# A change to a kernel

A Trainium2 kernel in Tile for eight cores. Each change is traced through the code before it is run; then its result is given, and at the end why.

## The inputs

From the reference program:

~~~python
kernel_name = 'mk_hybrid_d1_jaxref_r8_9d45ff'
~~~

The reference program's inputs, by name, type and shape, before any split over the cores:

~~~text
L0_attn_a_x: bfloat16 [8, 256, 128]
L0_attn_a_norm_scale: bfloat16 [128]
L0_attn_a_in_w: bfloat16 [128, 512]
L0_attn_a_in_b: bfloat16 [512]
L0_attn_a_conv_w: bfloat16 [4, 256]
L0_attn_a_conv_b: bfloat16 [256]
L0_attn_a_xproj_w: bfloat16 [256, 96]
L0_attn_a_dt_w: bfloat16 [64, 256]
L0_attn_a_dt_b: bfloat16 [256]
L0_attn_a_A_log: bfloat16 [256, 16]
L0_attn_a_D: bfloat16 [256]
L0_attn_a_out_w: bfloat16 [256, 128]
L0_attn_a_out_b: bfloat16 [128]
L0_attn_b_W_uv: bfloat16 [128, 640]
L0_attn_b_b_uv: bfloat16 [640]
L0_attn_b_gamma: bfloat16 [2, 128]
L0_attn_b_beta: bfloat16 [2, 128]
L0_attn_b_W_out: bfloat16 [256, 128]
L0_attn_b_b_out: bfloat16 [128]
L0_ffn_router_w: bfloat16 [128, 8]
L0_ffn_w_gate: bfloat16 [8, 128, 352]
L0_ffn_w_up: bfloat16 [8, 128, 352]
L0_ffn_w_down: bfloat16 [8, 352, 128]
~~~

## The kernel

This version passes the check below. Parts that the changes do not touch are left out, as marked.

~~~python
import concourse.bass as bass
import concourse.tile as tile
from concourse import mybir
F32 = mybir.dt.float32
BF = mybir.dt.bfloat16
ACT = mybir.ActivationFunctionType
ALU = mybir.AluOpType
P = 128
T = 256
H = 128
I = 256
N = 16
R = 64
K = 4
E = 8
INTER = 352
NT = E * INTER // P
SILU_SET = "silu_and_others"
EXP_SET = "natural_log_exp_and_others"
def input_shard_spec():
    return {"L0_attn_a_x": (("core_a", "core_b", "hbm"), None, None)}
def mixed_tiles():
    res = []
    for e in range(1, E):
        if (e * INTER) % P:
            res.append(((e * INTER) // P, e, (e * INTER) % P))
    return res
PE, AE, DVE, POOL, HW = "PE", "ACT", "DVE", "POOL", "HW"
class Root:
    def __init__(self, shape, tile=None, bank=False):
        self.shape, self.tile, self.is_bank = list(shape), tile, bank
        self.hist, self.last_mm, self.users, self.slot = [], None, [], None
class Lazy:
    def __init__(self, root, chain=(), box=None):
        self.root, self.chain, self.box = root, chain, box
    def __getitem__(self, idx):
        box = self.box
        if box is None:
            tup = idx if isinstance(idx, tuple) else (idx,)
            box = []
            for k, n in enumerate(self.root.shape):
                s = tup[k] if k < len(tup) else slice(None)
                box.append(s.indices(n)[:2] if isinstance(s, slice) else (s, s + 1))
        return Lazy(self.root, self.chain + ((None, idx, None),), box)
    def _call(self, name, *a, **kw):
        return Lazy(self.root, self.chain + ((name, a, kw),), self.box)
    def rearrange(self, *a, **kw):
        return self._call("rearrange", *a, **kw)
    def unsqueeze(self, *a):
        return self._call("unsqueeze", *a)
    def broadcast_to(self, *a):
        return self._call("broadcast_to", *a)
    def real(self, tile=None):
        o = self.root.tile if tile is None else tile
        for name, a, kw in self.chain:
            o = o[a] if name is None else getattr(o, name)(*a, **kw)
        return o
class Op:
    __slots__ = ("i", "eng", "fn", "kw", "dur", "lat", "preds", "succs", "banks", "first", "start", "xfer", "prio", "tag")
class EngineProxy:
    def __init__(self, plan, eng, real):
        self._plan, self._eng, self._real = plan, eng, real
    def __getattr__(self, name):
        def record(*args, **kw):
            for key, a in zip(("out", "value"), args):
                kw[key] = a
            return self._plan.add(self._eng, name, getattr(self._real, name), kw)
        return record
def overlap(a, b):
    return all(x[0] < y[1] and y[0] < x[1] for x, y in zip(a, b))
def covers(a, b):
    return all(x[0] <= y[0] and y[1] <= x[1] for x, y in zip(a, b))
class Plan:
    LAT = {PE: 190, AE: 150, DVE: 140, POOL: 130}
    SELF = {PE: 0, AE: 140, DVE: 125, POOL: 60}
    CAP = {"A": 3, "B": 2, "ACC": 3, "T": 3}
    def __init__(self, nc, banks):
        self.nc, self.banks, self.ops = nc, banks, []
        self.table = Root([1])
        self.vector = EngineProxy(self, DVE, nc.vector)
        self.gpsimd = EngineProxy(self, POOL, nc.gpsimd)
        self.scalar = EngineProxy(self, AE, nc.scalar)
        self.tensor = EngineProxy(self, PE, nc.tensor)
        self.sync = EngineProxy(self, HW, nc.sync)
    def bank(self, cls):
        r = Root([128, 512], bank=True)
        r.cls = cls
        return Lazy(r)
    def add(self, eng, name, fn, kw):
        op = Op()
        op.i, op.eng, op.fn, op.kw, op.tag = len(self.ops), eng, fn, kw, name
        op.preds, op.succs, op.banks, op.first, op.xfer, op.start = {}, [], [], None, 0, None
        reads, writes = [], []
        for k, v in kw.items():
            if isinstance(v, Lazy):
                (writes if k == "out" else reads).append(v)
        if name == "preload_act_table_set":
            writes.append(Lazy(self.table)[:])
        elif name == "activation" and kw["func"].name not in ("Copy", "Identity", "Relu", "Square"):
            reads.append(Lazy(self.table)[:])
        if name == "dma_start":
            op.eng = POOL if eng == POOL else HW
        self.estimate(op, name, kw)
        for v in reads:
            for o, box, w in v.root.hist:
                if w and overlap(box, v.box):
                    self.edge(o, op)
        for v in writes:
            for o, box, w in v.root.hist:
                if overlap(box, v.box):
                    self.edge(o, op)
            if eng == PE:
                if v.root.last_mm is not None:
                    self.edge(v.root.last_mm, op)
                v.root.last_mm = op
        for v in reads:
            v.root.hist.append((op, v.box, False))
        for v in writes:
            v.root.hist = [h for h in v.root.hist if h[0] is op or not covers(v.box, h[1])]
            v.root.hist.append((op, v.box, True))
        for v in reads + writes:
            r = v.root
            if r.is_bank and r not in op.banks:
                op.banks.append(r)
                if not r.users:
                    op.first = r
                r.users.append(op)
        self.ops.append(op)
        return op
    def edge(self, a, b):
        if a is not b:
            b.preds[a] = True
    def latency(self, a, b):
        if a.tag == "dma_start":
            return a.lat
        return self.SELF[a.eng] if a.eng == b.eng else self.LAT[a.eng]
    def shape(self, v):
        return v.real(self.banks[0] if v.root.is_bank else None)
    def estimate(self, op, name, kw):
        eng = op.eng
        op.lat = 0
        lazies = {k: v for k, v in kw.items() if isinstance(v, Lazy)}
        key = "in_" if name in ("bn_stats", "max") else "out"
        n = 1
        if key in lazies:
            for d in list(self.shape(lazies[key]).shape)[1:]:
                n *= d
        wide = any(v.root.is_bank or self.shape(v).dtype == mybir.dt.float32
                   for k, v in lazies.items() if not k.startswith("scalar"))
        psum = any(v.root.is_bank for v in lazies.values())
        ptr = sum(1 for k in ("scalar1", "scalar2", "scalar", "scale", "bias") if isinstance(kw.get(k), Lazy))
        if name == "dma_start":
            op.dur = 510 if eng == POOL else 377
            ap = self.shape(kw["out"])
            per = n * 2
            op.xfer = per * ap.shape[0] / 340 * (1.9 if ap.shape[-1] < 256 else 1.0)
            op.lat = 1550 + op.xfer
        elif eng == PE:
            f32 = self.shape(kw["lhsT"]).dtype == mybir.dt.float32
            op.dur = 4 * n * 0.45 + 230 if f32 else max(18, n * 0.47 + 3)
        elif name == "preload_act_table_set":
            op.dur = 1283
        elif eng == AE:
            op.dur = (51 if psum else 93) + n / 1.2 + 40 * ptr
        elif eng == DVE:
            rate = {"tensor_tensor": 1.04 if wide else 0.52, "scalar_tensor_tensor": 1.04,
                    "tensor_tensor_scan": 2.08, "memset": 0.6, "bn_stats": 1.04, "max": 0.5}.get(
                        name, 1.04 if psum else 0.52 if wide else 0.26)
            op.dur = 66 + n * rate + 60 * ptr
        else:
            pw = kw.get("op") == ALU.pow
            op.dur = 505 if pw else 125 + 0.89 * n if name == "affine_select" else 30 + 0.84 * n if name == "memset" else \
                110 + 0.8 * n + 60 * ptr
    def schedule(self, begin):
        ops = self.ops
        for o in ops:
            o.succs = []
        for o in ops:
            for p in o.preds:
                p.succs.append(o)
        for o in reversed(ops):
            o.prio = o.dur + max((self.latency(o, s) + s.prio for s in o.succs), default=0)
        best = None
        for _ in range(6):
            end, order = self.forward(begin)
            if end is not None and (best is None or end < best[0]):
                best = (end, order, {o: o.start for o in ops}, {r: r.slot for r in self.roots()})
            if end is None:
                break
            self.backward()
        self.length = best[0]
        for o in ops:
            o.start = best[2][o]
        for r, s in best[3].items():
            r.slot = s
        return best[1]
    def roots(self):
        seen = {}
        for o in self.ops:
            for r in o.banks:
                seen[r] = True
        return list(seen)
    def forward(self, begin):
        free = dict(begin)
        left = {o: len(o.preds) for o in self.ops}
        ready = {o: 0 for o in self.ops}
        cand = {e: [] for e in free}
        for o in self.ops:
            if not left[o]:
                cand[o.eng].append(o)
        slots = [0] * len(self.banks)
        used = {c: 0 for c in self.CAP}
        remaining = {r: len(r.users) for r in self.roots()}
        owner = [None] * len(self.banks)
        order, dma_free, end = [], 0, 0
        while len(order) < len(self.ops):
            pick = None
            for e, cs in cand.items():
                if not cs:
                    continue
                if e == HW:
                    o = min(cs, key=lambda o: o.i)
                    t = max(free[e], ready[o])
                    key = (t, 0, o.i)
                    if pick is None or key < pick[0]:
                        pick = (key, o, t)
                    continue
                avail = [slots[k] for k in range(len(slots)) if owner[k] is None]
                opts = []
                for o in cs:
                    r = ready[o]
                    if o.first is not None:
                        if not avail or used[o.first.cls] >= self.CAP[o.first.cls]:
                            continue
                        r = max(r, min(avail))
                    opts.append((max(free[e], r), o))
                if not opts:
                    continue
                t0 = min(t for t, _ in opts)
                t, o = max(((t, o) for t, o in opts if t <= t0 + 60), key=lambda x: (x[1].prio - (x[0] - t0), -x[1].i))
                key = (t, -o.prio, o.i)
                if pick is None or key < pick[0]:
                    pick = (key, o, t)
            if pick is None:
                return None, None
            _, o, t = pick
            o.start = t
            free[o.eng] = t + o.dur
            end = max(end, t + o.dur)
            cand[o.eng].remove(o)
            order.append(o)
            if o.first is not None:
                k = min((k for k in range(len(slots)) if owner[k] is None), key=lambda k: slots[k])
                owner[k], o.first.slot = o.first, k
                used[o.first.cls] += 1
            for r in o.banks:
                remaining[r] -= 1
                slots[r.slot] = max(slots[r.slot], t + o.dur + 120)
                if not remaining[r]:
                    owner[r.slot] = None
                    used[r.cls] -= 1
            extra = 0
            if o.tag == "dma_start":
                dma_free = max(dma_free, t + o.dur + 650) + o.xfer
                extra = dma_free + 900
            for s in o.succs:
                left[s] -= 1
                ready[s] = max(ready[s], extra or t + o.dur + self.latency(o, s))
                if not left[s]:
                    cand[s.eng].append(s)
        return end, order
    def backward(self):
        fin = {o: o.start + o.dur for o in self.ops}
        left = {o: len(o.succs) for o in self.ops}
        ready = {o: 0 for o in self.ops}
        free, cand = {}, {}
        for o in self.ops:
            free.setdefault(o.eng, 0)
            cand.setdefault(o.eng, [])
            if not left[o]:
                cand[o.eng].append(o)
        done, res = 0, {}
        while done < len(self.ops):
            pick = None
            for e, cs in cand.items():
                if not cs:
                    continue
                t0 = max(free[e], min(ready[o] for o in cs))
                o = max((o for o in cs if ready[o] <= t0), key=lambda o: (fin[o], o.i))
                if pick is None or t0 < pick[0]:
                    pick = (t0, o)
            t, o = pick
            cand[o.eng].remove(o)
            free[o.eng] = t + o.dur
            res[o] = t + o.dur
            done += 1
            for p in o.preds:
                left[p] -= 1
                ready[p] = max(ready[p], t + o.dur + self.latency(p, o))
                if not left[p]:
                    cand[p.eng].append(p)
        for o in self.ops:
            o.prio = res[o]
    def issue(self, begin, fill):
        order = self.schedule(begin)
        busy = [[] for _ in self.banks]
        for r in self.roots():
            busy[r.slot].append((min(o.start for o in r.users), max(o.start + o.dur for o in r.users) + 150))
        pe_end = begin[PE]
        for o in order:
            if o.eng == PE:
                if o.start - pe_end > 250:
                    for k, bank in enumerate(self.banks):
                        if all(b <= pe_end or a >= o.start for a, b in busy[k]):
                            fill(bank, int((o.start - pe_end) * 0.6 / 107))
                            break
                pe_end = o.start + o.dur
            kw = {k: (v.real(self.banks[v.root.slot] if v.root.is_bank else None) if isinstance(v, Lazy) else v)
                  for k, v in o.kw.items()}
            args = [kw.pop(k) for k in ("out", "value") if k in kw] if o.tag in ("matmul", "memset", "preload_act_table_set") else []
            o.fn(*args, **kw)
class Moe:
    def __init__(self, net, tag, src, dtype):
        self.net, self.tag, self.src = net, tag, src
        self.res = net.t([P, H], dtype, "res_" + tag)
        self.dW = net.t([P, E, P], BF, "dW_" + tag[-1])
        self.xs = net.t([P, E, P], BF, "xs_" + tag[-1])
        self.hd = net.t([P, NT, P], BF, "hid_" + tag[-1])
        self.sg = net.t([P, NT, P], BF, "sg_" + tag[-1])
        self.po, self.pu = None, {}
    def norm(self):
        net, nc, tag = self.net, self.net.nc, self.tag
        self.mv, self.rs = net.stats(self.src[:], tag)
        self.xc = net.t([P, H], F32, "xc_" + tag)
        nc.vector.tensor_scalar(out=self.xc[:], in0=self.src[:], scalar1=self.mv[:, 0:1], scalar2=None, op0=ALU.subtract)
    def evac(self, eng, out, in_):
        if eng is self.net.nc.scalar:
            self.net.act(out, in_, ACT.Copy)
        else:
            eng.tensor_copy(out=out, in_=in_)
    def route(self, eng):
        net = self.net
        xcT = net.t([P, P], F32, "xcT_" + self.tag)
        pt = net.bank("T")
        net.mm(pt[:, :P], self.xc[:], net.identf[:], True, True)
        self.evac(eng, xcT[:], pt[:, :P])
        self.pr = net.bank("ACC")
        net.mm(self.pr[:, :E], xcT[:], net.routerf[:], True, True)
    def scale(self):
        net = self.net
        self.xn = net.t([P, H], BF, "xn_" + self.tag)
        net.nc.vector.tensor_scalar(out=self.xn[:], in0=self.xc[:], scalar1=self.rs[:], scalar2=None, op0=ALU.mult)
    def transpose(self, eng):
        net = self.net
        self.xT = net.t([P, P], BF, "xT_" + self.tag)
        pt = net.bank("T")
        net.mm(pt[:, :P], self.xn[:], net.ident[:], True, True)
        self.evac(eng, self.xT[:], pt[:, :P])
    def top2(self):
        net, nc, tag, pr = self.net, self.net.nc, self.tag, self.pr
        top = net.t([P, 8], F32, "top" + tag)
        nmid = net.t([P, 1], F32, "nmid" + tag)
        self.d = net.t([P, E], F32, "d" + tag)
        self.sel = net.t([P, E], F32, "sel" + tag)
        nc.vector.max(out=top[:], in_=pr[:, :E])
        nc.vector.tensor_scalar(out=nmid[:], in0=top[:, 0:1], scalar1=top[:, 1:2], scalar2=0.5, op0=ALU.add, op1=ALU.mult)
        nc.vector.tensor_scalar(out=self.d[:], in0=pr[:, :E], scalar1=nmid[:], scalar2=None, op0=ALU.subtract)
        nc.vector.tensor_scalar(out=self.sel[:], in0=pr[:, :E], scalar1=top[:, 1:2], scalar2=0.5, op0=ALU.is_ge, op1=ALU.mult)
        net.act(self.d[:], self.d[:], ACT.Tanh, scale=self.rs[:])
    def weights(self):
        net = self.net
        self.we = net.t([P, E], F32, "we" + self.tag)
        net.nc.vector.scalar_tensor_tensor(out=self.we[:], in0=self.d[:], scalar=1.0, in1=self.sel[:], op0=ALU.add, op1=ALU.mult)
    def spread(self):
        for e in range(0, E, 4):
            self.net.diag(self.dW[:, e : e + 4], self.we[:, e : e + 4], 4)
    def experts(self, k):
        net, es = self.net, slice(4 * k, 4 * k + 4)
        pxs = net.bank("T")
        net.mm(pxs[:], self.xn[:], self.dW[:, es].rearrange("p e t -> p (e t)"), True, True)
        net.act(self.xs[:, es].rearrange("p e t -> p (e t)"), pxs[:], ACT.Copy)
    def gate(self, k):
        net, w = self.net, min(4, NT - 4 * k)
        wgf = net.wg[:].rearrange("p e i -> p (e i)")
        pg = net.bank("A")
        for q in range(w):
            net.mm(pg[:, q * P : (q + 1) * P], wgf[:, (4 * k + q) * P : (4 * k + q + 1) * P], self.xT[:], True, True)
        net.act(self.sg[:, 4 * k : 4 * k + w].rearrange("p g t -> p (g t)"), pg[:, : w * P], ACT.Silu)
    def up(self, k):
        net, w = self.net, min(4, NT - 4 * k)
        wuf = net.wu[:].rearrange("p e i -> p (e i)")
        pu = self.pu[k] = net.bank("B")
        for q in range(w):
            gg = 4 * k + q
            o = pu[:, q * P : (q + 1) * P]
            if gg in net.mixed:
                e, _, z = net.mixed[gg]
                net.mm(o, net.wuz[:, z, 0], self.xs[:, e - 1], True, False)
                net.mm(o, net.wuz[:, z, 1], self.xs[:, e], False, True)
            else:
                net.mm(o, wuf[:, gg * P : (gg + 1) * P], self.xs[:, gg * P // INTER], True, True)
    def hid(self, k):
        w = min(4, NT - 4 * k)
        gs = slice(4 * k, 4 * k + w)
        self.net.nc.vector.tensor_tensor(out=self.hd[:, gs].rearrange("p g t -> p (g t)"), in0=self.pu.pop(k)[:, : w * P],
                                         in1=self.sg[:, gs].rearrange("p g t -> p (g t)"), op=ALU.mult)
    def down(self, k):
        net = self.net
        if k == 0:
            self.po = net.bank("ACC")
        for g in range(4 * k, min(4 * k + 4, NT)):
            net.mm(self.po[:, :H], self.hd[:, g], net.wd[:, g], g == 0, g == NT - 1)
    def finish(self):
        self.net.nc.vector.tensor_tensor(out=self.res[:], in0=self.po[:, :H], in1=self.src[:], op=ALU.add)
class Gau:
    def __init__(self, net, s, src):
        self.net, self.s, self.src = net, s, src
        self.tag, self.ts = f"g{s}", slice(s * P, (s + 1) * P)
    def norm(self):
        self.mv, self.rs = self.net.stats(self.src[:], self.tag)
    def scale(self):
        net = self.net
        self.xn = net.t([P, H], BF, "xn_" + self.tag)
        net.nc.vector.tensor_scalar(out=self.xn[:], in0=self.src[:], scalar1=self.mv[:, 0:1], scalar2=self.rs[:],
                                    op0=ALU.subtract, op1=ALU.mult)
    transpose, evac = Moe.transpose, Moe.evac
    def qk(self):
        net, nc, g = self.net, self.net.nc, self.net.gbf
        base = net.t([P, P], BF, "base" + self.tag)
        pb = net.bank("T")
        net.mm(pb[:, :P], net.wuv[:, 512:640], self.xT[:], True, False)
        net.mm(pb[:, :P], net.buv[:, 512:640], net.ones[:, :P], False, True)
        net.act(base[:], pb[:, :P], ACT.Silu)
        nc.vector.tensor_scalar(out=net.kT[:, self.ts], in0=base[:], scalar1=g[:, 1:2], scalar2=g[:, 3:4], op0=ALU.mult, op1=ALU.add)
        nc.vector.tensor_scalar(out=net.qT[:, self.ts], in0=base[:], scalar1=g[:, 0:1], scalar2=g[:, 2:3], op0=ALU.mult, op1=ALU.add)
    def vu(self):
        net = self.net
        pv = net.bank("T")
        net.mm(pv[:, :256], self.xT[:], net.wuv[:, 256:512], True, False)
        net.mm(pv[:, :256], net.ones[:, :P], net.buv[:, 256:512], False, True)
        net.act(net.v[:, self.s], pv[:, :256], ACT.Silu)
        pu = net.bank("T")
        for c in range(2):
            cs = slice(c * P, (c + 1) * P)
            net.mm(pu[:, cs], net.wuv[:, cs], self.xT[:], True, False)
            net.mm(pu[:, cs], net.buv[:, cs], net.ones[:, :P], False, True)
        net.act(net.u[:, :, self.ts], pu[:, :T].rearrange("p (c t) -> p c t", c=2), ACT.Silu)
class Attn:
    def __init__(self, net, s, g):
        self.net, self.s, self.src, self.ts = net, s, g.src, g.ts
        self.res = net.t([P, H], F32, f"x3_{s}")
    def scores(self):
        net, nc = self.net, self.net.nc
        psc = net.bank("B")
        for j in range(2):
            net.mm(psc[:, j * P : (j + 1) * P], net.kT[:, j * P : (j + 1) * P], net.qT[:, self.ts], True, True)
        rl = net.t([P, 2 * P], BF, f"rl{self.s}")
        self.sq = net.t([P, 2, P], BF, f"sq{self.s}")
        if self.s == 0:
            nc.vector.tensor_scalar(out=rl[:], in0=psc[:, :T], scalar1=0.0, scalar2=None, op0=ALU.max)
        else:
            net.act(rl[:], psc[:, :T], ACT.Relu)
        nc.vector.tensor_tensor(out=self.sq[:].rearrange("p j n -> p (j n)"), in0=rl[:], in1=rl[:], op=ALU.mult)
    def apply(self):
        net = self.net
        pa = net.bank("A")
        for c in range(2):
            for j in range(2):
                net.mm(pa[:, c * P : (c + 1) * P], net.v[:, j, c * P : (c + 1) * P], self.sq[:, j], j == 0, j == 1)
        self.ua = net.t([P, 2, P], BF, f"ua{self.s}")
        net.nc.vector.tensor_tensor(out=self.ua[:], in0=pa[:, :T].rearrange("p (c t) -> p c t", c=2),
                                    in1=net.u[:, :, self.ts], op=ALU.mult)
    def out(self):
        net = self.net
        po = net.bank("ACC")
        net.mm(po[:, :H], self.ua[:, 0], net.w_out[:, 0], True, False)
        net.mm(po[:, :H], net.ones[:, :P], net.b_out[:], False, False)
        net.mm(po[:, :H], self.ua[:, 1], net.w_out[:, 1], False, True)
        net.nc.vector.tensor_tensor(out=self.res[:], in0=po[:, :H], in1=self.src[:], op=ALU.add)
class Net:
    def __init__(self, tc, ins, out, sb, ps):
        self.tc, self.ins, self.out, self.sb = tc, ins, out, sb
        self.nc = Plan(tc.nc, [ps.tile([P, 512], F32, name=f"bank{k}") for k in range(8)])
        self.rings = {}
    def t(self, shape, dtype, name, bufs=1):
        ring = self.rings.setdefault(name, [])
        if len(ring) < bufs:
            ring.append(Lazy(Root(shape, self.sb.tile(shape, dtype, name=f"{name}_{len(ring)}"))))
            return ring[-1]
        ring.append(ring.pop(0))
        return ring[-1]
    def bank(self, tag):
        return self.nc.bank(tag)
    def mm(self, out, lhsT, rhs, start, stop):
        return self.nc.tensor.matmul(out, lhsT=lhsT, rhs=rhs, start=start, stop=stop)
    def act(self, out, in_, func, **kw):
        return self.nc.scalar.activation(out=out, in_=in_, func=func, **kw)
    def diag(self, out, col, n):
        self.nc.gpsimd.affine_select(out=out, in_=col.unsqueeze(2).broadcast_to([P, n, P]), pattern=[[0, n], [-1, P]],
                                     base=0, channel_multiplier=1, compare_op=ALU.is_equal, fill=0.0)
    def consts(self):
        nc = self.nc
        self.mask = self.t([P, T], BF, "mask")
        nc.vector.memset(self.mask[:], 1.0)
        for k in range(1, K):
            nc.vector.memset(self.mask[: K - k, k - 1 : k], 0.0)
        self.mhalf = self.t([P, 1], F32, "mhalf")
        nc.vector.memset(self.mhalf[:], -0.5)
        self.xT = self.t([P, K - 1 + T], BF, "xT")
        nc.vector.memset(self.xT[:, : K - 1], 0.0)
        self.aall = self.t([P, 4, 4, 4, P], F32, "aall")
        nc.vector.memset(self.aall[:].rearrange("p a b c t -> p (a b c) t")[:, :, 0:1], 0.0)
    def loads(self):
        nc, i, t = self.nc, self.ins, self.t
        self.ident = self.t([P, P], BF, "ident")
        nc.gpsimd.memset(self.ident[:], 1.0)
        nc.gpsimd.affine_select(out=self.ident[:], in_=self.ident[:], pattern=[[-1, P]], base=0,
                                channel_multiplier=1, compare_op=ALU.is_equal, fill=0.0)
        sp, aq, pq = nc.sync, nc.scalar, nc.gpsimd
        row = lambda ap: ap.rearrange("(o i) -> o i", o=1)
        self.x = [t([P, H], BF, f"x{s}") for s in range(2)]
        self.in_w = t([P, 2 * I], BF, "in_w")
        self.convw_bc = t([P, K, I], BF, "convw_bc")
        self.alog = t([P, 2, N], BF, "alog")
        self.xproj = t([P, 2, R + 2 * N], BF, "xproj")
        self.dt_w = t([R + 2 * N, I], BF, "dt_w")
        self.nscale = t([P, 1], BF, "nscale")
        self.dt_b = t([P, 2], BF, "dt_b")
        self.c5 = t([P, I], BF, "c5")
        self.b5 = t([K, I], BF, "b5")
        nc.vector.memset(self.c5[:], 0.0)
        self.warm = t([P, P], BF, "warm")
        nc.vector.memset(self.warm[:], 1.0)
        self.ones = self.warm
        rows = t([P, I + H + 640 + H], BF, "rows")
        nc.vector.memset(self.dt_w[R:], 0.0)
        nc.vector.memset(rows[:], 0.0)
        self.dcol = t([P, 2], BF, "dcol")
        pq.dma_start(out=self.nscale[:], in_=i["L0_attn_a_norm_scale"][:].rearrange("(p o) -> p o", o=1))
        pq.dma_start(out=self.c5[:K], in_=i["L0_attn_a_conv_w"][:, :])
        pq.dma_start(out=self.b5[:K], in_=i["L0_attn_a_in_b"][:I].partition_broadcast(K))
        pq.dma_start(out=self.c5[K : K + 1], in_=row(i["L0_attn_a_conv_b"][:]))
        self.in_bg, self.out_b = rows[:, :I], rows[:, I : I + H]
        self.buv, self.b_out = rows[:, I + H : I + H + 640], rows[:, I + H + 640 :]
        sp.dma_start(out=self.x[0][:], in_=i["L0_attn_a_x"][0, 0:P, :])
# ... lines 546 to 555 left out
    def late_loads(self):
# ... lines 557 to 568 left out
        for a in range(2):
            es = slice(a * h2, (a + 1) * h2)
            sp.dma_start(out=self.wg[:, es], in_=i["L0_ffn_w_gate"][es].rearrange("e h i -> h e i"))
            sp.dma_start(out=self.wu[:, es], in_=i["L0_ffn_w_up"][es].rearrange("e h i -> h e i"))
        sp.dma_start(out=self.wd[:], in_=i["L0_ffn_w_down"][:, :, :].flatten().rearrange("(n p h) -> p n h", p=P, h=H))
        self.wuv = t([P, 640], BF, "wuv")
        sp.dma_start(out=self.wuv[:], in_=i["L0_attn_b_W_uv"][:, :])
        sp.dma_start(out=self.buv[:1], in_=row(i["L0_attn_b_b_uv"][:]))
        self.gb = t([P, 4], BF, "gb")
        sp.dma_start(out=self.gb[:, 0:2], in_=i["L0_attn_b_gamma"][:, :].rearrange("g p -> p g"), allow_slow_non_contiguous=True)
        sp.dma_start(out=self.gb[:, 2:4], in_=i["L0_attn_b_beta"][:, :].rearrange("g p -> p g"), allow_slow_non_contiguous=True)
        self.w_out = t([P, 2, H], BF, "w_out")
        sp.dma_start(out=self.w_out[:], in_=i["L0_attn_b_W_out"][:, :].rearrange("(c p) h -> p c h", p=P))
        sp.dma_start(out=self.b_out[:1], in_=row(i["L0_attn_b_b_out"][:]))
    def stats(self, src, tag, rms=False):
        nc = self.nc
        st = self.t([P, 6], F32, "st_" + tag)
        mv = self.t([P, 2], F32, "mv_" + tag)
        ve = self.t([P, 1], F32, "ve_" + tag)
        rs = self.t([P, 1], F32, "rs_" + tag)
        nc.vector.bn_stats(out=st[:], in_=src)
        nc.vector.bn_aggr(out=mv[:], in_=st[:])
        if rms:
            nc.vector.tensor_scalar(out=ve[:], in0=mv[:, 1:2], scalar1=1.0 + 1e-6, scalar2=1e-11, op0=ALU.mult, op1=ALU.add)
        else:
            nc.vector.tensor_scalar(out=ve[:], in0=mv[:, 1:2], scalar1=1e-5, scalar2=None, op0=ALU.add)
        nc.gpsimd.tensor_tensor(out=rs[:], in0=ve[:], in1=self.mhalf[:], op=ALU.pow)
        return mv, rs
    def mamba_pre(self):
        nc, t, tc = self.nc, self.t, self.tc
        ident, T3 = self.ident, (lambda ap: ap.rearrange("p (c t) -> p c t", c=2))
        nc.scalar.preload_act_table_set(EXP_SET)
        self.a_neg = t([P, 2, N], F32, "a_neg")
        self.act(self.a_neg[:], self.alog[:], ACT.Exp)
        nc.scalar.preload_act_table_set(SILU_SET)
        nsc = t([P, 1], F32, "nsc")
        wk = t([P, K, I], BF, "wk")
        xn = [t([P, H], BF, f"xn_m{s}") for s in range(2)]
        mv, rs, pt, pc = [None] * 2, [None] * 2, [None] * 2, [None] * 2
        def make_xn(s):
            nc.vector.tensor_scalar(out=xn[s][:], in0=self.x[s][:], scalar1=mv[s][:, 0:1], scalar2=rs[s][:],
                                    op0=ALU.subtract, op1=ALU.mult)
            pt[s] = self.bank("T")
            self.mm(pt[s][:, :P], xn[s][:], ident[:], True, True)
        def make_wk(c):
            cs = slice(c * P, (c + 1) * P)
            nc.vector.tensor_tensor(out=wk[:, :, cs], in0=self.in_w[:, cs].unsqueeze(1).broadcast_to([P, K, P]),
                                    in1=self.convw_bc[:, :, cs], op=ALU.mult)
        def make_xT(s):
            nc.vector.tensor_scalar(out=self.xT[:, K - 1 + s * P : K - 1 + (s + 1) * P], in0=pt[s][:, :P], scalar1=nsc[:],
                                    scalar2=None, op0=ALU.mult)
        def conv_mm(s, c):
            cs = slice(c * P, (c + 1) * P)
            for k in range(K):
                self.mm(pc[s][:, cs], wk[:, k, cs], self.xT[:, s * P + k : s * P + k + P], k == 0, False)
            self.mm(pc[s][:, cs], self.c5[:, cs], self.mask[:, s * P : (s + 1) * P], False, True)
        for s in range(2):
            mv[s], rs[s] = self.stats(self.x[s][:], f"m{s}", rms=True)
            if s == 0:
                nc.vector.tensor_copy(out=nsc[:], in_=self.nscale[:])
        nc.gpsimd.tensor_tensor(out=self.c5[:K], in0=self.c5[:K], in1=self.b5[:], op=ALU.mult)
        px = self.bank("B")
        make_xn(0)
        for c in range(2):
            self.mm(px[: R + 2 * N, c * P : (c + 1) * P], self.xproj[:, c, :], ident[:], True, True)
        make_xT(0)
        make_wk(0)
        pc[0], pc[1] = self.bank("A"), self.bank("A")
        conv_mm(0, 0)
        make_xn(1)
        make_wk(1)
        make_xT(1)
        nc.vector.tensor_scalar(out=self.a_neg[:], in0=self.a_neg[:], scalar1=-1.0, scalar2=None, op0=ALU.mult)
        dtb = t([P, 2], F32, "dtb")
        xpT = t([R + 2 * N, 2, P], BF, "xpT")
# ... lines 644 to 648 left out
        for q in range(4):
            self.diag(self.dA[:, 0, 4 * q : 4 * q + 4], self.a_neg[:, 0, 4 * q : 4 * q + 4], 4)
        pw = self.bank("ACC")
        self.act(xpT[:].rearrange("p c i -> p (c i)"), px[: R + 2 * N, :T], ACT.Copy)
        conv_mm(0, 1)
        self.act(conv[:, :, :P], T3(pc[0][:, :T]), ACT.Silu)
        conv_mm(1, 0)
        conv_mm(1, 1)
        for c in range(2):
            self.mm(pw[:, c * I : (c + 1) * I], xpT[:, c], self.dt_w[:], True, True)
        nc.vector.tensor_copy(out=dtb[:], in_=self.dt_b[:])
        nc.vector.tensor_copy(out=wz[:].rearrange("p c i -> p (c i)"), in_=pw[:])
        self.act(conv[:, :, P:], T3(pc[1][:, :T]), ACT.Silu)
        nc.scalar.preload_act_table_set(EXP_SET)
        self.bc = t([P, 2, 2 * N], F32, "bc")
# ... lines 664 to 668 left out
        def z_mm(s):
            ts = slice(s * P, (s + 1) * P)
            pz[s] = self.bank("ACC")
            for c in range(2):
                cs = slice(c * P, (c + 1) * P)
                for k in range(2):
                    self.mm(pz[s][:, cs], wz[:, k, cs], conv[:, k, ts], k == 0, k == 1)
        def bc_mm(s):
            pb[s] = self.bank("T")
            for c in range(2):
                self.mm(pb[s][:, : 2 * N], conv[:, c, s * P : (s + 1) * P], self.xproj[:, c, R:], c == 0, c == 1)
        def z_min(s, c):
            ts = slice(s * P, (s + 1) * P)
            nc.vector.tensor_scalar(out=zm[:, c, ts], in0=pz[s][:, c * P : (c + 1) * P], scalar1=dtb[:, c : c + 1], scalar2=30.0,
                                    op0=ALU.add, op1=ALU.min)
        def bc_evac(s):
            nc.vector.tensor_copy(out=self.bc[:, s], in_=pb[s][:, : 2 * N])
        def z_exp(s, cr):
            ts = slice(s * P, (s + 1) * P)
            self.act(zm[:, cr, ts], zm[:, cr, ts], ACT.Exp)
        def z_ln(s, cr):
            ts = slice(s * P, (s + 1) * P)
            self.act(zm[:, cr, ts], zm[:, cr, ts], ACT.Ln, bias=1.0)
        def z_delta(s, c):
            ts = slice(s * P, (s + 1) * P)
            nc.vector.scalar_tensor_tensor(out=self.delta[:, c, ts], in0=pz[s][:, c * P : (c + 1) * P], scalar=dtb[:, c : c + 1],
                                           in1=zm[:, c, ts], op0=ALU.add, op1=ALU.max)
            nc.vector.tensor_tensor(out=dx[:, c, ts], in0=self.delta[:, c, ts], in1=conv[:, c, ts], op=ALU.mult)
        def dx_t(s, c, pd):
            self.mm(pd[:, c * P : (c + 1) * P], dx[:, c, s * P : (s + 1) * P], ident[:], True, True)
# ... lines 699 to 759 left out
    def idx(self, j):
        return j // 8, (j // 4) % 2, j % 4
    def expo(self, j):
        s, c, q = self.idx(j)
        pe = self.bank("A")
        for r in range(4):
            self.mm(pe[:, r * P : (r + 1) * P], self.dA[:, c, 4 * q + r], self.delta[:, c, s * P : (s + 1) * P], True, True)
        self.act(self.aall[:, s * 2 + c, q, :, 1:], pe[:].rearrange("p (r t) -> p r t", r=4)[:, :, 1:], ACT.Exp)
    def dbx(self, j):
        s, c, q = self.idx(j)
        pb = self.pb[j] = self.bank("B")
        self.mm(pb[:], self.dxT[:, s, c], self.dB[:, s, 4 * q : 4 * q + 4].rearrange("p n t -> p (n t)"), True, s == 0)
        if s == 1:
            self.mm(pb[:].rearrange("p (r t) -> p r t", r=4)[:, :, 0], self.ident[:], self.ah[:, c, 4 * q : 4 * q + 4], False, True)
    def scan(self, j):
        s, c, q = self.idx(j)
        self.nc.vector.tensor_tensor_scan(
            out=self.h[:, s, c, 4 * q : 4 * q + 4].rearrange("p r t -> p (r t)"),
            data0=self.aall[:, s * 2 + c, q].rearrange("p r t -> p (r t)"),
            data1=self.pb.pop(j)[:], initial=0.0, op0=ALU.mult, op1=ALU.add)
    def carry(self, c):
        self.nc.gpsimd.tensor_tensor(out=self.ah[:, c], in0=self.a0[:, c], in1=self.h[:, 0, c, :, P - 1], op=ALU.mult)
    def tr(self, j):
        s, c, q = self.idx(j)
        ph = self.bank("T")
        for r in range(4):
            self.mm(ph[:, r * P : (r + 1) * P], self.h[:, s, c, 4 * q + r], self.ident[:], True, True)
        hT = self.hT[j] = self.t([P, 4, P], BF, "hT", bufs=10)
        self.act(hT[:].rearrange("p r i -> p (r i)"), ph[:], ACT.Copy)
    def cm(self, j):
        s, c, q = self.idx(j)
        if q == 0:
            self.pys[s, c] = self.bank("ACC")
        hT = self.hT.pop(j)
        for r in range(4):
            self.mm(self.pys[s, c][:, :P], hT[:, r], self.dC[:, s, 4 * q + r], q == 0 and r == 0, q == 3 and r == 3)
        if q == 0:
            self.mm(self.pys[s, c][:, :P], self.dD[:, c], self.conv[:, c, s * P : (s + 1) * P], False, False)
    def ssm_out(self, s, c):
        ts = slice(s * P, (s + 1) * P)
        self.nc.vector.tensor_tensor(out=self.ssm[:, c, ts], in0=self.pys[s, c][:, :P], in1=self.gate[:, c, ts], op=ALU.mult)
    def gates(self):
        for s in range(2):
            pg = self.bank("A")
            for c in range(2):
                cs = slice(c * P, (c + 1) * P)
                self.mm(pg[:, cs], self.in_w[:, I + c * P : I + (c + 1) * P], self.xT[:, K - 1 + s * P : K - 1 + (s + 1) * P], True, False)
                self.mm(pg[:, cs], self.in_bg[:, cs], self.ones[:, :P], False, True)
            self.act(self.gate[:, :, s * P : (s + 1) * P], pg[:, :T].rearrange("p (c t) -> p c t", c=2), ACT.Silu)
    def out_proj(self, s):
        ts = slice(s * P, (s + 1) * P)
        po = self.bank("ACC")
        self.mm(po[:, :H], self.ssm[:, 0, ts], self.out_w[:, 0], True, False)
        self.mm(po[:, :H], self.ones[:, :P], self.out_b[:], False, False)
        self.mm(po[:, :H], self.ssm[:, 1, ts], self.out_w[:, 1], False, True)
        self.nc.vector.tensor_tensor(out=self.x1[s][:], in0=po[:, :H], in1=self.x[s][:], op=ALU.add)
    def pad_up(self):
        nc = self.nc
        self.mixed = {g: (e, sp, k) for k, (g, e, sp) in enumerate(mixed_tiles())}
        self.wuz = self.t([P, len(self.mixed), 2, P], BF, "wuz")
        nc.gpsimd.memset(self.wuz[:], 0.0)
        wuf = self.wu[:].rearrange("p e i -> p (e i)")
        for g, (e, sp, k) in self.mixed.items():
            nc.gpsimd.tensor_copy(out=self.wuz[:, k, 0, :sp], in_=wuf[:, g * P : g * P + sp])
            nc.gpsimd.tensor_copy(out=self.wuz[:, k, 1, sp:], in_=wuf[:, g * P + sp : (g + 1) * P])
    def gau_consts(self):
        nc, t = self.nc, self.t
        self.gbf = t([P, 4], F32, "gbf")
        nc.gpsimd.tensor_copy(out=self.gbf[:], in_=self.gb[:])
        nc.gpsimd.tensor_scalar(out=self.gbf[:, 0:1], in0=self.gbf[:, 0:1], scalar1=1.0 / T, scalar2=None, op0=ALU.mult)
        nc.gpsimd.tensor_scalar(out=self.gbf[:, 2:3], in0=self.gbf[:, 2:3], scalar1=1.0 / T, scalar2=None, op0=ALU.mult)
        self.routerf = t([P, E], F32, "routerf")
        nc.gpsimd.tensor_copy(out=self.routerf[:], in_=self.router[:])
        self.qT = t([P, T], BF, "qT")
        self.kT = t([P, T], BF, "kT")
        self.v = t([P, 2, 256], BF, "v")
        self.u = t([P, 2, T], BF, "u")
    def run(self):
        self.body()
        tc, plan = self.tc, self.nc
        with tc.manual_schedule(engines={mybir.EngineType.PE, mybir.EngineType.Activation, mybir.EngineType.DVE,
                                         mybir.EngineType.Pool}):
            plan.issue({PE: 300, AE: 1520, DVE: 80, POOL: 20, HW: 0}, self.fill)
        self.gather()
    def fill(self, bank, n):
        warm = self.warm.real()
        for w in [4] * (n // 4) + [1] * (n % 4):
            self.tc.nc.tensor.matmul(bank[:, : w * P].rearrange("p (a b) -> p a b", a=w), lhsT=warm[:],
                                     rhs=warm[:].unsqueeze(1).broadcast_to([P, w, P]), start=True, stop=True)
    def body(self):
        tc, nc, t = self.tc, self.nc, self.t
        self.pb, self.hT, self.pys = {}, {}, {}
        self.h = t([P, 2, 2, N, P], BF, "h")
        self.ssm = t([P, 2, T], BF, "ssm")
        self.gate = t([P, 2, T], BF, "gate")
        self.dD = t([P, 2, P], BF, "dD")
# ... lines 856 to 861 left out
        tr, cm = self.tr, self.cm
        self.act(self.a0[:], self.a0[:], ACT.Exp)
        nx = 9
        for k in range(3, 8):
# ... lines 866 to 871 left out
            if k == 3:
                for q in range(4):
                    self.diag(self.dB[:, 1, 4 * q : 4 * q + 4], self.bc[:, 1, 4 * q : 4 * q + 4], 4)
                self.carry(0)
                self.diag(self.dD[:], self.dcol[:], 2)
                for q in range(4):
                    self.diag(self.dC[:, 1, 4 * q : 4 * q + 4], self.bc[:, 1, N + 4 * q : N + 4 * q + 4], 4)
            if k == 7:
                nc.scalar.preload_act_table_set(SILU_SET)
# ... lines 881 to 1009 left out
    def gather(self):
        tc, nc = self.tc, self.tc.nc
        every = [self.sb.tile([P, 8, H], BF, name=f"every{s}") for s in range(2)]
        with tc.collective(replica_groups=[list(range(8))], shared_outs=[e[:] for e in every], sems=2) as cc:
            for s in range(2):
                cc.remote_dma_broadcast_einops(every[s][:], self.x4[s][:].real(), remote_sem=cc.sems[s], repeat="R p f -> S p R f")
            for s in range(2):
                cc.wait_inc(cc.sems[s], 16, acquire=[every[s][:]])
        for s in range(2):
            nc.sync.dma_start(out=self.out[:, s * P : (s + 1) * P, :].rearrange("r p h -> p r h"), in_=every[s][:])
def kernel(tc: tile.TileContext, ins: dict, outs: list) -> None:
    with tc.tile_pool(name="sb", bufs=1) as sb, tc.tile_pool(name="ps", bufs=1, space=bass.MemoryType.PSUM) as ps:
        Net(tc, ins, outs[0], sb, ps).run()
~~~

## The check

Each version is built for the chip and then run in the instruction-level simulator with its race detector on. The run must end, and the outputs must be finite and agree with the reference within bounds. A version can fail by a data race, a semaphore race, a deadlock, NaN or inf, wrong values, a read of memory that it has not written, or a refusal by the build. The simulator fills memory that was never written with NaN and refuses most reads of bytes that still belong to an earlier tile. Tile gives a tile its slot at its first write; tiles of one tag take their slots in the order in which the code first writes them, while other ready work may be reordered; a deadlock over slots is found when the kernel is built.

## Change 1, to the kernel above

~~~diff
--- before.py
+++ after.py
@@ -15,6 +15,7 @@
 E = 8
 INTER = 352
 NT = E * INTER // P
+RMS = 1.0 + 1e-6
 SILU_SET = "silu_and_others"
 EXP_SET = "natural_log_exp_and_others"
 def input_shard_spec():
@@ -56,7 +57,7 @@
             o = o[a] if name is None else getattr(o, name)(*a, **kw)
         return o
 class Op:
-    __slots__ = ("i", "eng", "fn", "kw", "dur", "lat", "preds", "succs", "banks", "first", "start", "xfer", "prio", "tag")
+    __slots__ = ("i", "eng", "fn", "kw", "dur", "lat", "preds", "succs", "banks", "first", "start", "xfer", "prio", "tag", "work")
 class EngineProxy:
     def __init__(self, plan, eng, real):
         self._plan, self._eng, self._real = plan, eng, real
@@ -73,6 +74,7 @@
 class Plan:
     LAT = {PE: 190, AE: 150, DVE: 140, POOL: 130}
     SELF = {PE: 0, AE: 140, DVE: 125, POOL: 60}
+    WARM = 5000
     CAP = {"A": 3, "B": 2, "ACC": 3, "T": 3}
     def __init__(self, nc, banks):
         self.nc, self.banks, self.ops = nc, banks, []
@@ -101,6 +103,7 @@
         if name == "dma_start":
             op.eng = POOL if eng == POOL else HW
         self.estimate(op, name, kw)
+        op.work = op.dur
         for v in reads:
             for o, box, w in v.root.hist:
                 if w and overlap(box, v.box):
@@ -154,7 +157,7 @@
             ap = self.shape(kw["out"])
             per = n * 2
             op.xfer = per * ap.shape[0] / 340 * (1.9 if ap.shape[-1] < 256 else 1.0)
-            op.lat = 1550 + op.xfer
+            op.lat = (1900 if eng == POOL else 1550) + op.xfer
         elif eng == PE:
             f32 = self.shape(kw["lhsT"]).dtype == mybir.dt.float32
             op.dur = 4 * n * 0.45 + 230 if f32 else max(18, n * 0.47 + 3)
@@ -168,7 +171,7 @@
                         name, 1.04 if psum else 0.52 if wide else 0.26)
             op.dur = 66 + n * rate + 60 * ptr
         else:
-            pw = kw.get("op") == ALU.pow
+            pw = ALU.pow in (kw.get("op"), kw.get("op1"))
             op.dur = 505 if pw else 125 + 0.89 * n if name == "affine_select" else 30 + 0.84 * n if name == "memset" else \
                 110 + 0.8 * n + 60 * ptr
     def schedule(self, begin):
@@ -179,7 +182,7 @@
             for p in o.preds:
                 p.succs.append(o)
         for o in reversed(ops):
-            o.prio = o.dur + max((self.latency(o, s) + s.prio for s in o.succs), default=0)
+            o.prio = 1e6 if o is self.first else o.dur + max((self.latency(o, s) + s.prio for s in o.succs), default=0)
         best = None
         for _ in range(6):
             end, order = self.forward(begin)
@@ -245,6 +248,8 @@
                 return None, None
             _, o, t = pick
             o.start = t
+            if o.eng == PE:
+                o.dur = o.work * (1.0 if t > self.WARM else 2.0)
             free[o.eng] = t + o.dur
             end = max(end, t + o.dur)
             cand[o.eng].remove(o)
@@ -261,8 +266,8 @@
                     used[r.cls] -= 1
             extra = 0
             if o.tag == "dma_start":
-                dma_free = max(dma_free, t + o.dur + 650) + o.xfer
-                extra = dma_free + 900
+                dma_free = max(dma_free, t + o.dur + (900 if o.eng == POOL else 650)) + o.xfer
+                extra = dma_free + 1000
             for s in o.succs:
                 left[s] -= 1
                 ready[s] = max(ready[s], extra or t + o.dur + self.latency(o, s))
@@ -300,7 +305,7 @@
                 if not left[p]:
                     cand[p.eng].append(p)
         for o in self.ops:
-            o.prio = res[o]
+            o.prio = 1e6 if o is self.first else res[o]
     def issue(self, begin, fill):
         order = self.schedule(begin)
         busy = [[] for _ in self.banks]
@@ -312,7 +317,7 @@
                 if o.start - pe_end > 250:
                     for k, bank in enumerate(self.banks):
                         if all(b <= pe_end or a >= o.start for a, b in busy[k]):
-                            fill(bank, int((o.start - pe_end) * 0.6 / 107))
+                            fill(bank, int((o.start - pe_end) * (0.9 if pe_end < self.WARM else 0.7) / 107))
                             break
                 pe_end = o.start + o.dur
             kw = {k: (v.real(self.banks[v.root.slot] if v.root.is_bank else None) if isinstance(v, Lazy) else v)
@@ -372,13 +377,14 @@
         self.we = net.t([P, E], F32, "we" + self.tag)
         net.nc.vector.scalar_tensor_tensor(out=self.we[:], in0=self.d[:], scalar=1.0, in1=self.sel[:], op0=ALU.add, op1=ALU.mult)
     def spread(self):
-        for e in range(0, E, 4):
-            self.net.diag(self.dW[:, e : e + 4], self.we[:, e : e + 4], 4)
+        for e in range(0, E, 2):
+            self.net.diag(self.dW[:, e : e + 2], self.we[:, e : e + 2], 2)
     def experts(self, k):
-        net, es = self.net, slice(4 * k, 4 * k + 4)
-        pxs = net.bank("T")
-        net.mm(pxs[:], self.xn[:], self.dW[:, es].rearrange("p e t -> p (e t)"), True, True)
-        net.act(self.xs[:, es].rearrange("p e t -> p (e t)"), pxs[:], ACT.Copy)
+        net = self.net
+        for e in (4 * k, 4 * k + 2):
+            pxs = net.bank("T")
+            net.mm(pxs[:, : 2 * P], self.xn[:], self.dW[:, e : e + 2].rearrange("p e t -> p (e t)"), True, True)
+            net.act(self.xs[:, e : e + 2].rearrange("p e t -> p (e t)"), pxs[:, : 2 * P], ACT.Copy)
     def gate(self, k):
         net, w = self.net, min(4, NT - 4 * k)
         wgf = net.wg[:].rearrange("p e i -> p (e i)")
@@ -530,7 +536,7 @@
         self.b5 = t([K, I], BF, "b5")
         nc.vector.memset(self.c5[:], 0.0)
         self.warm = t([P, P], BF, "warm")
-        nc.vector.memset(self.warm[:], 1.0)
+        nc.first = nc.vector.memset(self.warm[:], 1.0)
         self.ones = self.warm
         rows = t([P, I + H + 640 + H], BF, "rows")
         nc.vector.memset(self.dt_w[R:], 0.0)
@@ -580,19 +586,14 @@
         self.w_out = t([P, 2, H], BF, "w_out")
         sp.dma_start(out=self.w_out[:], in_=i["L0_attn_b_W_out"][:, :].rearrange("(c p) h -> p c h", p=P))
         sp.dma_start(out=self.b_out[:1], in_=row(i["L0_attn_b_b_out"][:]))
-    def stats(self, src, tag, rms=False):
+    def stats(self, src, tag, eps=1e-5):
         nc = self.nc
         st = self.t([P, 6], F32, "st_" + tag)
         mv = self.t([P, 2], F32, "mv_" + tag)
-        ve = self.t([P, 1], F32, "ve_" + tag)
         rs = self.t([P, 1], F32, "rs_" + tag)
         nc.vector.bn_stats(out=st[:], in_=src)
         nc.vector.bn_aggr(out=mv[:], in_=st[:])
-        if rms:
-            nc.vector.tensor_scalar(out=ve[:], in0=mv[:, 1:2], scalar1=1.0 + 1e-6, scalar2=1e-11, op0=ALU.mult, op1=ALU.add)
-        else:
-            nc.vector.tensor_scalar(out=ve[:], in0=mv[:, 1:2], scalar1=1e-5, scalar2=None, op0=ALU.add)
-        nc.gpsimd.tensor_tensor(out=rs[:], in0=ve[:], in1=self.mhalf[:], op=ALU.pow)
+        nc.gpsimd.scalar_tensor_tensor(out=rs[:], in0=mv[:, 1:2], scalar=eps, in1=self.mhalf[:], op0=ALU.add, op1=ALU.pow)
         return mv, rs
     def mamba_pre(self):
         nc, t, tc = self.nc, self.t, self.tc
@@ -623,9 +624,9 @@
                 self.mm(pc[s][:, cs], wk[:, k, cs], self.xT[:, s * P + k : s * P + k + P], k == 0, False)
             self.mm(pc[s][:, cs], self.c5[:, cs], self.mask[:, s * P : (s + 1) * P], False, True)
         for s in range(2):
-            mv[s], rs[s] = self.stats(self.x[s][:], f"m{s}", rms=True)
+            mv[s], rs[s] = self.stats(self.x[s][:], f"m{s}", eps=1e-11 / RMS)
             if s == 0:
-                nc.vector.tensor_copy(out=nsc[:], in_=self.nscale[:])
+                nc.vector.tensor_scalar(out=nsc[:], in0=self.nscale[:], scalar1=RMS**-0.5, scalar2=None, op0=ALU.mult)
         nc.gpsimd.tensor_tensor(out=self.c5[:K], in0=self.c5[:K], in1=self.b5[:], op=ALU.mult)
         px = self.bank("B")
         make_xn(0)
@@ -817,7 +818,8 @@
         nc = self.nc
         self.mixed = {g: (e, sp, k) for k, (g, e, sp) in enumerate(mixed_tiles())}
         self.wuz = self.t([P, len(self.mixed), 2, P], BF, "wuz")
-        nc.gpsimd.memset(self.wuz[:], 0.0)
+        for k in range(len(self.mixed)):
+            nc.gpsimd.memset(self.wuz[:, k], 0.0)
         wuf = self.wu[:].rearrange("p e i -> p (e i)")
         for g, (e, sp, k) in self.mixed.items():
             nc.gpsimd.tensor_copy(out=self.wuz[:, k, 0, :sp], in_=wuf[:, g * P : g * P + sp])
@@ -839,8 +841,8 @@
         tc, plan = self.tc, self.nc
         with tc.manual_schedule(engines={mybir.EngineType.PE, mybir.EngineType.Activation, mybir.EngineType.DVE,
                                          mybir.EngineType.Pool}):
-            plan.issue({PE: 300, AE: 1520, DVE: 80, POOL: 20, HW: 0}, self.fill)
-        self.gather()
+            plan.issue({PE: 400, AE: 1520, DVE: 80, POOL: 460, HW: 0}, self.fill)
+            self.gather()
     def fill(self, bank, n):
         warm = self.warm.real()
         for w in [4] * (n // 4) + [1] * (n % 4):
~~~

### Trace

1. Hunks, in order.
 - `RMS = 1.0 + 1e-6` is a new module constant. `Op.__slots__` gains "work".
 - Plan gets `WARM = 5000`, `op.work = op.dur`, other DMA latency numbers, and a pow test that also looks at `op1`.
 - `prio` becomes 1e6 for `self.first`, in `schedule` and in `backward`.
 - `forward` rewrites `o.dur` for PE ops. `issue` changes the count passed to `fill`.
 - `spread` and `experts` work on pairs of experts: `dW`, `xs`, and T banks at half width.
 - `nc.first` is set to the `warm` memset.
 - `stats` drops `ve` and uses one Pool `scalar_tensor_tensor`. `nsc` gets the factor `RMS**-0.5`.
 - The `wuz` memset is split per k.
 - `run` changes the begin times and moves `self.gather()` inside `manual_schedule`.

2. New names. `nc.first = nc.vector.memset(...)`: `nc` in `loads` is `self.nc`, the Plan, and `record` returns `self._plan.add(...)`, which ends in `return op`. So `Plan.first` is an Op. It is read only in `schedule` and `backward`, and both run from `plan.issue` after `self.body()`. Whether `body` calls `loads` is in left-out lines, but nothing else printed fills `warm`, `x` and `in_w`. `op.work` has its slot and is set after `estimate`, which sets `op.dur` on every branch. Both attributes exist before use.

3. Does `fill` read `warm` before it is written? `warm` has no predecessor, so the memset is a DVE candidate at the start. At t = 80 the choice is `max` over `prio - (t - t0)`, and 1e6 exceeds a length in nanoseconds for a kernel of this size. The memset is thus the first DVE op. The first fill can be emitted only just before a PE op with start above 400 + 250. The memset at 80 is picked before any such op, because `pick` takes the smallest t over the engines. The fill matmul therefore follows the write in program order, and Tile adds the wait.

4. Does a fill overwrite a live bank, now that `o.dur` may belong to another pass than the best one? `schedule` restores `start` and `slot` but not `dur`. For PE ops near 5000 the duration may be off by a factor of two.
 - `busy` takes the maximum of `o.start + o.dur` over users. The last user of a printed bank is a reader on AE or DVE, whose `dur` is never rewritten.
 - `pe_end` may be wrong by one matmul. The test `b <= pe_end` still runs under `o.start - pe_end > 250`, so the reader ended well before `o.start`.
 - The pick window is 60, so that reader stands before o in `order`.
 - A later owner with `a >= o.start` begins after the fill, and its first matmul has start=True in the printed groups. On PE, matmuls complete in program order.
 So no fill lands between a producer and its reader. The count only grows, 0.9 or 0.7 in place of 0.6, and w*P stays at most 512 columns, which is one bank.

5. Can `forward` return None, so that `best[0]` fails? The caps are A 3, B 2, ACC 3 and T 3 over eight banks.
 - With ACC and B full, three slots stay for A and T.
 - `experts` now takes two T banks, each with one matmul and one Copy, and neither bank's release needs the other.
 - A banks in `gate`, `gates` and `expo` are released by one activation. `pc[1]` opens only when `xT` is written, because its columns from 128 cover both halves.
 - `apply` can hold A while `v[:, 1]` still needs T, but there are only two Attn objects, so a third slot remains for ops that release by themselves.
 - B waits for `sg` or `aall`, made through A. ACC waits for things made through T, A and B, and in `out_proj` also for `ssm[:, 1]`, made through another ACC bank.
 No circular hold is visible. Callers in left-out lines cannot be followed further.

6. `spread`, by hand. e = 0: out `dW[:, 0:2]` is [P, 2, P], and the input `we[:, 0:2]` is broadcast to [P, 2, P] with pattern [[0, 2], [-1, P]]. e = 2, 4, 6 likewise, so all eight columns are covered. `experts(0)` runs e = 0 and 2; `experts(1)` runs 4 and 6. Each matmul gives 256 fp32 columns, half a bank, and Copy reads `pxs[:, :256]`. The output `xs[:, e:e+2]` is 256 wide. `up` reads `xs[:, e-1]` and `xs[:, e]`, whose boxes overlap the recorded writes, so the edges exist.

7. `stats`. `scalar_tensor_tensor(out=rs, in0=mv[:, 1:2], scalar=eps, in1=mhalf, op0=add, op1=pow)` gives (var + eps)^-0.5.
 - Operands: all are SBUF fp32 and [P, 1], so Pool touches no PSUM. The old code already ran pow on Pool through `tensor_tensor`. Whether Pool takes the fused form, the Trainium skill does not say; nothing printed refuses it.
 - Dependencies: `in0` and `in1` are Lazy and are recorded as reads. `bn_aggr` writes `mv[:]`, which overlaps box 1:2, and `mhalf` is memset in `consts`.
 - `ve` has no other printed reader. The callers `Moe.norm` and `Gau.norm` pass two arguments and get eps 1e-5, as before.

8. Mamba values. Old: (var·RMS + 1e-11)^-0.5. New: (var + 1e-11/RMS)^-0.5 · RMS^-0.5, the second factor sitting in `nsc`. These are equal. `nsc` scales `xT` in `make_xT`, and `xn` goes only to the transpose bank feeding it. Both s take the factor, since `nsc` is one column. `rs` is not rescaled anywhere printed, and a leftover factor would be 5e-7 anyway.

9. `wuz`. e·352 mod 128 for e = 1..7 is 96, 64, 32, 0, 96, 64, 32, so six entries. Six memsets of [P, 2, P] cover all of it. The copies for k overlap box k, which gives the Pool edge to memset k. Each core copies within its own partitions, so stale reads across Q7 cores do not arise.

10. `gather` inside the block. `every` tiles are fresh and written only by the broadcast. `self.x4[s]` is written earlier by planned ops, and `issue` emits them all before `gather` starts. Tile tracks accesses through the real tiles, so the send waits for `x4`. Two different semaphores, `cc.sems[0]` and `cc.sems[1]`, each meet a wait of 16. The output DMA goes on SP, which is not in the manual set, and `acquire=[every[s][:]]` ties its source to the wait. Inside the block the program order of the four engines is kept, and the collective comes last, so no earlier op is stuck behind its waits. How the builder treats a collective inside `manual_schedule` is not printed; no line shows a refusal.

11. Begin times and DMA latencies steer the model, and through it the order, bank slots and fills that `issue` emits. The order of dependent operations comes from recorded edges, act-table edges through `self.table` included, and from Tile's waits. Removing `ve` removes one DVE op, and its role is taken by the direct `mv` to Pool edge.

12. Weighing. No fault is found. The riskiest places are the collective in the manual block and the fused Pool pow. The riskiest access to data is the fill's read of `warm`, closed by the 1e6 priority. The forecast is that the version should pass, with remaining doubt on the builder's acceptance of those two.

Verdict before the run: it passes the check (chance of passing: 83 in 100).

### Result

The version was refused by the build.

~~~text
ValueError: I-296: Engine Pool is invalid for TensorScalarPtr instruction. Must be DVE. A scalar_tensor_tensor runs only on the Vector engine (DVE), and the compiler refuses the program. Use nc.vector.scalar_tensor_tensor
~~~

## Trying a fix

I-296 says that a `scalar_tensor_tensor` is a TensorScalarPtr instruction that only DVE runs, while the program puts it on Pool. The line is in `stats`: `nc.gpsimd.scalar_tensor_tensor(out=rs[:], in0=mv[:, 1:2], scalar=eps, in1=self.mhalf[:], op0=ALU.add, op1=ALU.pow)`. `EngineProxy` records it and `issue` later calls it on the real Pool engine. Change 1 brought it in when it folded the DVE add and the Pool power into one instruction. The other printed uses, in `weights` and `z_delta`, are on `nc.vector`. A repair has to form variance plus eps and raise it to -0.5 without that instruction. Two Pool instructions, `tensor_scalar` and `tensor_tensor`, keep the work off DVE and use forms that the passing kernel already builds on Pool.

~~~diff
--- before.py
+++ after.py
@@ -594,5 +594,7 @@
         nc.vector.bn_stats(out=st[:], in_=src)
         nc.vector.bn_aggr(out=mv[:], in_=st[:])
-        nc.gpsimd.scalar_tensor_tensor(out=rs[:], in0=mv[:, 1:2], scalar=eps, in1=self.mhalf[:], op0=ALU.add, op1=ALU.pow)
+        ve = self.t([P, 1], F32, "ve_" + tag)
+        nc.gpsimd.tensor_scalar(out=ve[:], in0=mv[:, 1:2], scalar1=eps, scalar2=None, op0=ALU.add)
+        nc.gpsimd.tensor_tensor(out=rs[:], in0=ve[:], in1=self.mhalf[:], op=ALU.pow)
         return mv, rs
     def mamba_pre(self):
~~~

`gau_consts` already runs an immediate `tensor_scalar` on Pool, and the old `stats` ran this power there, so both forms should build. `ve` costs 4 bytes per partition for each tag, as before. The recorded box of `ve` orders the two instructions, and the value is unchanged. The refusal may have hidden a fault of `gather` inside `manual_schedule` or of the new bank order; that is the main doubt. Chance of passing: 83 in 100.

The patched version passed the check.

The run confirms that the build takes both Pool forms in `stats` and that the check passes; the patched version was not run on a chip. The patch cures the fault for the check. It gives up the single fused Pool instruction and brings `ve` back. "`ve` costs 4 bytes per partition" counts only its data: an SBUF tile is padded to 32 bytes. The printed code shows no other place to mend.

## Why change 1 failed

The deciding rule comes from the build's message: a `scalar_tensor_tensor` runs only on the Vector engine. Operand sizes, dtypes and memory play no part in it.

Nothing objects while the kernel is recorded, because `record` in `EngineProxy` only stores the call. The real engine meets it at `o.fn(*args, **kw)` in `issue`.

Before the change the addition stood on `nc.vector` as a `tensor_scalar`, and Pool received only the pow as a `tensor_tensor`, so neither engine was handed a form that it refuses.

On a chip. The build refuses this version, so no program exists and nothing reaches a chip.

The trace in hindsight. Step 7 went wrong. It quoted the call, left open whether Pool takes the fused form, and closed with "nothing printed refuses it". It also leaned on pow already running on Pool through `tensor_tensor`, which shows the ALU operation, not the instruction.

The printed code gave a strong hint. The other printed `scalar_tensor_tensor` calls are on `nc.vector`. In the printed lines of the passing kernel, Pool receives only `tensor_tensor`, `tensor_scalar`, `tensor_copy`, `memset`, `affine_select` and DMAs. The pair of instruction and engine was new, so it needed positive support.

Step 10 speaks of the collective's waits as something that earlier ops might be stuck behind. By default `cc.wait_inc` executes nothing; later accesses to `every[s][:]` wait. Its conclusion stands.

In step 5 the list of what a B bank waits for is incomplete. In `dbx` with s == 1 the second matmul also reads `ah`, which `carry` makes from scans that themselves read B banks, and in `up` the matmuls read `xs`, made through T. So B can wait on B, and that hold was not examined. The change did not add it, and the patched version, which keeps it, passed.

To carry over. When a change fuses two operations into one instruction on another engine, check that this engine accepts that instruction, not merely the ALU operation; `scalar_tensor_tensor` is accepted on the Vector engine only.
